# A change to a kernel

A Trainium2 kernel in raw Bass. Each change is traced through the code before it is run; then its result is given, and at the end why.

## The inputs

From the reference program:

~~~python
kernel_name = 'mk_flamingo_gated_d2_seqx_r8_8a2b3d'
~~~

The reference program's inputs, by name, type and shape:

~~~text
x: float32 [16, 64, 256]
ctx_1024: float32 [16, 64, 128]
mask_BxS2_bf1: bool [16, 64]
g_xattn: float32 [2]
g_ffn: float32 [2]
L0_xattn_Wq: float32 [256, 256]
L0_xattn_bq: float32 [256]
L0_xattn_Wk: float32 [128, 256]
L0_xattn_bk: float32 [256]
L0_xattn_Wv: float32 [128, 256]
L0_xattn_bv: float32 [256]
L0_xattn_Wkv_dca: float32 [128, 512]
L0_xattn_bkv_dca: float32 [512]
L0_xattn_qn_w: float32 [16]
L0_xattn_qn_b: float32 [16]
L0_xattn_kn_w: float32 [16]
L0_xattn_kn_b: float32 [16]
L0_xattn_kn_dca_w: float32 [16]
L0_xattn_kn_dca_b: float32 [16]
L0_xattn_Wo: float32 [256, 256]
L0_xattn_bo: float32 [256]
L0_ffn_gate_w: float32 [16, 256]
L0_ffn_Wg: float32 [16, 256, 64]
L0_ffn_Wu: float32 [16, 256, 64]
L0_ffn_Wd: float32 [16, 64, 256]
L0_ffn_sWg: float32 [256, 64]
L0_ffn_sWu: float32 [256, 64]
L0_ffn_sWd: float32 [64, 256]
L0_ffn_shared_gate_w: float32 [256, 1]
L1_xattn_Wq: float32 [256, 2048]
L1_xattn_Wk: float32 [128, 1024]
L1_xattn_Wv: float32 [128, 1024]
L1_xattn_Wo: float32 [2048, 256]
L1_ffn_lut: float32 [16]
L1_ffn_gate_idx: int32 [688, 256]
L1_ffn_up_idx: int32 [688, 256]
L1_ffn_down_idx: int32 [256, 688]
~~~

## The kernel

This version passes the check below. Parts that the changes do not touch are left out, as marked.

~~~python
from contextlib import ExitStack
import numpy as np
import concourse.bass as bass
from concourse import mybir
ALU = mybir.AluOpType
ACT = mybir.ActivationFunctionType
F32 = mybir.dt.float32
F32R = mybir.dt.float32r
BF16 = mybir.dt.bfloat16
I32 = mybir.dt.int32
U32 = mybir.dt.uint32
U8 = mybir.dt.uint8
AX = mybir.AxisListType.X
P = 128
B, S, D = 16, 64, 256
DV = 128
GROUPS = 4
TG = B * S // GROUPS
BG = TG // S
TILES = TG // P
DC = D // P
H0, HD0 = 16, 16
DCA = 16
MAIN = S - DCA
PARTS = ((0, MAIN), (MAIN, S))
# ... lines 26 to 30 left out
HALF = H1 // 2
PAIRS1 = HALF // 2
HG = H1 // GROUPS
INTER, LUT = 688, 16
FC = -(-INTER // P)
# ... lines 36 to 44 left out
NWA = 2 * DC * D + 4 * D
# ... lines 46 to 53 left out
        self.sem, self.per_group, self.n, self.base = sem, per_group, 0, 0
# ... lines 55 to 57 left out
    def up(self):
        self.n += 1
        return self.sem, 1
    def at(self, g, n):
        return self.sem, g * self.per_group + (n + self.base)
    def last(self, g):
        return self.at(g, self.n)
def build(nc, a):
    ctx = ExitStack()
    with ctx:
        def sb(name, shape, dt=F32):
            return ctx.enter_context(nc.sbuf_tensor(name, shape, dt))[:]
        def sem(name):
            return ctx.enter_context(nc.semaphore(name))
        def signals(phase, **per_group):
            return {k: Signal(sem(f"{phase}_{k}"), n) for k, n in per_group.items()}
        ps = ctx.enter_context(nc.psum_tensor("ps", [P, 8, 512], F32))[:]
# ... lines 75 to 78 left out
        ident, parity = const[:, 0:P], const[:, P:P + 2]
# ... lines 80 to 95 left out
        xT_hi = sb("xT_hi", [P, DC, TG], F32R)
        xT_lo = sb("xT_lo", [P, DC, TG], F32R)
        shared_r = sb("shared_r", [P, 2 * NWA], F32R)
        wB_hi = sb("wB_hi", [P, GROUPS * GB], F32R)
        wB_lo = sb("wB_lo", [P, GROUPS * GB], F32R)
        wS_hi = sb("wS_hi", [P, NWS], F32R)
# ... lines 102 to 108 stand in the diff
        wN_hi = sb("wN_hi", [P, H1, D], F32R)
        wN_lo = sb("wN_lo", [P, H1, D], F32R)
        work = sb("work", [P, 7800])
        workr = sb("workr", [P, 8 * TG + NSEL], F32R)
# ... lines 113 to 119 left out
        def split_tokens(v):
            return v.rearrange("p c n -> p (c n)")
        def bc_last(v, n):
            return v.unsqueeze(2).broadcast_to([v.shape[0], v.shape[1], n])
# ... lines 124 to 149 left out
        fg_hi, fu_hi, fd_hi = wF(wB_hi)
        fg_lo, fu_lo, fd_lo = wF(wB_lo)
        waited = sem("waited")
        const_in, gates_in, x0_in, x_in, ctxT_in, vec_in, lut_in, mask_in = (
            sem(n) for n in ("const_in", "gates_in", "x0_in", "x_in", "ctxT_in", "vec_in", "lut_in", "mask_in"))
        wA1_in, wA2_in, wS_in, sel_in, setup_pool, setup_act, setup_dve, out_done = (
            sem(n) for n in ("wA1_in", "wA2_in", "wS_in", "sel_in", "setup_pool", "setup_act", "setup_dve", "out_done"))
        ident_ready, mask_cleared = sem("ident_ready"), sem("mask_cleared")
# ... lines 158 to 168 stand in the diff
                     combT_done=1, combT_hi=1, combT_lo=1, gu_done=CH, tanh_ready=CH, h1=CH, h2=CH, bc_done=CH,
                     h3=CH, h_hi=CH, h_lo=CH, out_done=1, x_done=TILES, join_done=4, join_hi=4, join_lo=4)
        B_prep_in = sem("B_prep_in")
        C = signals("C", mask_ready=2, ctx_masked=TILES, cx_hi=1, cx_lo=1, q_done=2 * PAIRS1, q_ready=2 * PAIRS1,
                    scores_done=4, maxed=4, shifted=4, exp_ready=4, summed=4, recip_ready=4, probs_ready=4,
# ... lines 174 to 176 left out
        Dp = signals("D", gu_done=FC, tanh_ready=FC, h1=FC, h3=FC, h_hi=FC, h_lo=FC, out_done=1,
                     x_done=TILES)
        free_at_start = [s.start_at(n) for s, n in ((A["x_done"], 1), (Bp["x_done"], 1), (C["x_done"], 1),
                                                    (Dp["x_done"], 1), (Bp["join_lo"], 1), (Bp["h2"], 3), (Dp["h3"], 3))]
        def front_stats(dve, f, g):
            for t in range(TILES):
                nc.vector.bn_stats(stats[:, t, :], x[:, g * TILES + t, :]).then_inc(*front["stat"].up())
            for t in range(TILES):
                dve.wait_ge(*front["stat"].at(f, t + 1))
                dve.sem_inc(waited, 1)
                nc.vector.bn_aggr(mv[:, t, :], stats[:, t, :]).then_inc(*front["stat"].up())
            dve.wait_ge(*front["stat"].at(f, 4))
            nc.vector.tensor_scalar(ve, mv[:, :, 1], 1e-5, None, ALU.add).then_inc(*front["var_ready"].up())
# ... lines 190 to 197 left out
        def front_pool(pool, f):
            pool.wait_ge(*front["var_ready"].at(f, 1))
            nc.gpsimd.tensor_tensor(rstd, ve, expo, ALU.pow).then_inc(*front["rstd_ready"].up())
        def turn(src, to):
            for c in range(DC):
                for t in range(TILES):
                    last = nc.tensor.transpose(ps[:, to, c * TG + t * P:c * TG + (t + 1) * P],
                                               src[:, t, c * P:(c + 1) * P], ident)
            return last
# ... lines 207 to 218 stand in the diff
            pe.wait_ge(*front["lo_ready"].at(f, 1))
        def after(g):
            return (g + 1) % GROUPS
        def mm3(out, l_hi, l_lo, r_hi, r_lo, start, stop, loose=False):
            for i, (l, r) in enumerate(((l_hi, r_hi), (l_hi, r_lo), (l_lo, r_hi))):
                last = nc.tensor.matmul(out, l, r, start=start and i == 0, stop=stop and i == 2)
            return last
        take = carver(workA)
# ... lines 227 to 230 left out
        probs = take(TILES * 1024).rearrange("p (t k n) -> p t k n", t=TILES, n=S)
# ... lines 232 to 235 left out
        cols = take(NCOL)
        q_scale, q_shift = take(2), take(2)
        vnext = take(TILES * D).rearrange("p (t n) -> p t n", t=TILES)
        kx = take(DC * BG * PAIRS0 * S).rearrange("p (k a n) -> p k a n", a=PAIRS0, n=S)
# ... lines 240 to 249 stand in the diff
            pe.wait_ge(*A["ctx_hi"].at(n, 2))
            pe.wait_ge(*A["ctx_lo"].at(n, 2))
# ... lines 252 to 270 left out
        def pe_A_scores(pe, n, t):
            pe.wait_ge(*A["kT_ready"].at(n, 2 * PAIRS0))
            pe.wait_ge(*A["qx_ready"].at(n, 2))
            for c in range(DC):
                o = ps[:, 2 * t + c, :].rearrange("p (a b n) -> p a b n", a=PAIRS0, b=2)
# ... lines 276 to 283 stand in the diff
        def act_A_square(act, n):
            act.wait_ge(*A["kv_ready"].at(n, 4))
# ... lines 286 to 292 left out
        def act_A_qk(act, n):
            act.wait_ge(*A["qT_done"].at(n, 1))
            for h in range(2):
                nc.scalar.activation(qx[:, :, h, :], ps[:, 4, :].rearrange("p (k n) -> p k n", n=S), ACT.Identity,
                                     scale=q_scale[:, h:h + 1], bias=q_shift[:, h:h + 1]
# ... lines 298 to 374 left out
        def pe_A_out(pe, g):
            pe.wait_ge(*A["an_hi"].at(g, 1))
            pe.wait_ge(*A["an_lo"].at(g, 1))
            for t in range(TILES):
                for c in range(DC):
                    last = mm3(ps[:, 7, t * D:(t + 1) * D], aT_hi[:, c, t * P:(t + 1) * P],
# ... lines 381 to 389 stand in the diff
                           ).then_inc(*A["pT_ready"].up())
        def act_A_an(act, g):
            act.wait_ge(*A["pv_done"].at(g, 1))
            for b in range(2):
                for h in range(2):
                    src = ps[S * h:S * h + S, 6:8, :].rearrange("p t (k b h n) -> p (t k) b h n", b=2, h=2, n=HD0)
                    dst = an[S * b:S * b + S].rearrange("p t (k h n) -> p (t k) h n", k=8, h=2)
                    nc.scalar.copy(dst[:, :, h, :], src[:, :, b, h, :]).then_inc(*A["an_ready"].up())
        def act_A_upper(act, g):
            act.wait_ge(*A["anT_done"].at(g, 1))
            nc.scalar.copy(split_tokens(aT_hi), ps[:, 6, :]).then_inc(*A["an_hi"].up())
# ... lines 401 to 417 stand in the diff
                nc.vector.tensor_reduce(smA[:, t, 16 * i:16 * i + 16], probs[:, t, :, lo:hi], AX,
                                        ALU.add).then_inc(*A["summed"].up())
            dve.wait_ge(*A["summed"].at(g, 2 * t + 2))
            nc.vector.reciprocal(rcA[:, t, :], smA[:, t, :]).then_inc(*A["recip_ready"].up())
# ... lines 422 to 444 left out
        def pe_A_start(pe):
# ... lines 446 to 448 left out
            front_pe(pe, 1, 7)
            pe_A_turn(pe, 0)
# ... lines 451 to 460 stand in the diff
            pe_A_values(pe, g, 0)
            if more:
# ... lines 463 to 475 left out
            if more:
                pe_A_scores(pe, n, 1)
        def act_A_start(act):
            act_A_ctx(act, 0)
# ... lines 480 to 485 stand in the diff
            act_A_k(act, 0)
            act.wait_ge(wS_in, 16)
            nc.scalar.copy(wS_hi, stage[:, GB:GB + NWS]).then_inc(setup_act, 1)
            act.wait_ge(sel_in, 16)
            act.wait_ge(padded, 3)
            nc.scalar.copy(sel[0:E + 1].rearrange("p k n -> p (k n)"), stage[0:E + 1, 0:NSEL]).then_inc(setup_act, 1)
        def act_A(act, g, more, two_more):
# ... lines 493 to 508 stand in the diff
            if more:
                front_upper(act, g + 2, 1)
            act_A_an(act, g)
            act_A_upper(act, g)
        def dve_A_start(dve):
# ... lines 514 to 559 left out
            nc.vector.tensor_tensor(wS_lo, stage[:, GB:GB + NWS], wS_hi.bitcast(F32),
# ... lines 561 to 574 stand in the diff
            dve_A_sum(dve, g, 1)
            if more:
# ... lines 577 to 601 left out
        take = carver(work)
# ... lines 603 to 609 left out
        th, h1, h2, h3 = ([take(TG) for _ in range(3)] for _ in range(4))
        take_r = carver(workr)
        h_hi, h_lo = ([take_r(TG) for _ in range(3)] for _ in range(2))
# ... lines 613 to 620 left out
        JOIN = ((wM_hi, wM_lo), (wM_hi, wM_lo), (wN_hi, wN_lo), (wN_hi, wN_lo))
        def rows_B(k):
            return P if k < EC else F
        def gate_of(k):
            return ps[:, (3, 4, 1)[k % 3], 0:TG]
        def up_of(k):
            return ps[:, (3, 4, 1)[k % 3], TG:2 * TG]
# ... lines 628 to 638 left out
            def gate_up(k):
                pe.wait_ge(*Bp["h2"].at(g, k - 2))
                if k < EC:
                    col = slice(k % 2 * P, k % 2 * P + P)
                    for o, w_hi, w_lo in ((gate_of(k), eg_hi, eg_lo), (up_of(k), eu_hi, eu_lo)):
                        for c in range(DC):
                            last = mm3(o, w_hi[:, k // 2, c, col],
                                       w_lo[:, k // 2, c, col], xT_hi[:, c, :], xT_lo[:, c, :], c == 0, c == DC - 1)
                else:
                    for c in range(DC):
                        last = mm3(gate_of(k), sgu_hi[:, c, :], sgu_lo[:, c, :], xT_hi[:, c, :],
                                   xT_lo[:, c, :], c == 0, c == DC - 1)
                last.then_inc(*Bp["gu_done"].up())
# ... lines 652 to 657 left out
            def down(k):
                pe.wait_ge(*Bp["h_hi"].at(g, k + 1))
                pe.wait_ge(*Bp["h_lo"].at(g, k + 1))
                n = rows_B(k)
                d_hi, d_lo = (ed_hi[:, k // 2, k % 2, :], ed_lo[:, k // 2, k % 2, :]) if k < EC else (sd_hi, sd_lo)
                for t in range(TILES):
                    last = mm3(ps[:, 6 + t, 0:D], h_hi[k % 3][0:n, t * P:(t + 1) * P],
                               h_lo[k % 3][0:n, t * P:(t + 1) * P], d_hi, d_lo, k == 0, k == EC)
                return last
# ... lines 667 to 715 left out
            def tanh(k):
                act.wait_ge(*Bp["gu_done"].at(g, k + 1))
                n = rows_B(k)
                nc.scalar.activation(th[k % 3][0:n], gate_of(k)[0:n], ACT.Tanh,
                                     scale=0.5).then_inc(*Bp["tanh_ready"].up())
            def upper(k):
                act.wait_ge(*Bp["h3"].at(g, k + 1))
                n = rows_B(k)
                nc.scalar.copy(h_hi[k % 3][0:n], h3[k % 3][0:n]).then_inc(*Bp["h_hi"].up())
# ... lines 725 to 838 left out
        take = carver(work)
# ... lines 840 to 844 left out
        take_r = carver(workr)
        pT_hi, pT_lo = (take_r(TILES * 512).rearrange("p (t n) -> p t n", t=TILES) for _ in range(2))
        cx_hi, cx_lo = (take_r(TILES * DV).rearrange("p (t n) -> p t n", t=TILES) for _ in range(2))
        ident_r = take_r(P)
        neg_max = take_r(4 * 8).rearrange("p (s n) -> p s n", s=4)
        z_hi, z_lo = (shared_r[:, i * HALF * TG:(i + 1) * HALF * TG].rearrange("p (h n) -> p h n", h=HALF)
                      for i in range(2))
        idx = stage[:, 0:sum(ROUNDS)].bitcast(I32)
        TURNED = ((5, 0), (0, 5))
        def q_of(n):
# ... lines 855 to 861 stand in the diff
                return w[r][:, :, bass.ds(g * IG, IG)]
            return w[2][:, :, bass.ds(g * DG, DG)]
        def shape_r(v, r):
            return v.rearrange("p (c n) -> p c n", c=DC if r < 2 else FC)
# ... lines 866 to 879 left out
        def pe_C(pe, g, more):
# ... lines 881 to 911 left out
            def mix(u, t):
                n = u * BG + 2 * t
                if u == 0 and t == 0:
                    pe.wait_ge(*C["cx_lo"].at(g, 1))
                    pe.wait_ge(*C["q_ready"].at(g, 2 * PAIRS1))
                if t == 0:
                    pe.wait_ge(*C["pT_lo"].at(g, 2 * u + 2))
                if u:
                    pe.wait_ge(*C["z_lo"].at(g, n - 2))
                top, low = slice(0, S), slice(S, 2 * S)
                nc.tensor.matmul(z_of(n), cx_hi[top, t, :], pT_hi[top, t, :], start=True, stop=False)
                nc.tensor.matmul(z_of(n + 1), cx_hi[low, t, :], pT_hi[low, t, :], start=True, stop=False)
                nc.tensor.matmul(z_of(n), cx_hi[top, t, :], pT_lo[top, t, :], start=False, stop=False)
                nc.tensor.matmul(z_of(n + 1), cx_hi[low, t, :], pT_lo[low, t, :], start=False, stop=False)
                nc.tensor.matmul(z_of(n), cx_lo[top, t, :], pT_hi[top, t, :], start=False,
                                 stop=True).then_inc(*C["z_done"].up())
                nc.tensor.matmul(z_of(n + 1), cx_lo[low, t, :], pT_hi[low, t, :], start=False,
                                 stop=True).then_inc(*C["z_done"].up())
            def output(u, t, heads):
                if heads[0] == 0:
                    pe.wait_ge(*C["z_lo"].at(g, u * BG + 2 * t + 2))
                    if t == 0:
                        pe.wait_ge(*C["x_done"].at(g, u))
# ... lines 935 to 941 left out
            every, first, second = range(HALF), range(HALF // 2), range(HALF // 2, HALF)
# ... lines 943 to 960 left out
            output(0, 1, first)
            turn_probs(1, 0)
            turn_probs(1, 1)
            front_pe(pe, 9 + g, 3)
# ... lines 965 to 974 stand in the diff
            act.wait_ge(*C["q_done"].at(g, n + 1))
            nc.scalar.copy(qt[:, n % PAIRS1].rearrange("p b h n -> p h b n"),
                           q_of(n).rearrange("p (h b n) -> p h b n", h=2, b=BG)
# ... lines 978 to 985 left out
        def act_C(act, g, more):
            def exps(u, s):
# ... lines 988 to 990 left out
                nc.scalar.activation(split_tokens(pC[:, s]), ps[:, 3 + s, :], ACT.Exp,
                                     scale=HD1 ** -0.5).then_inc(*C["exp_ready"].up())
            def upper_probs(u):
                for s in range(2):
                    act.wait_ge(*C["pT_done"].at(g, 2 * u + s + 1))
                    dst = pT_hi.rearrange("p t (j n) -> p t j n", j=PAIRS1)[:, :, 2 * s:2 * s + 2, :]
                    nc.scalar.copy(dst.rearrange("p t j n -> p j t n"),
                                   ps[:, TURNED[u][s], :].rearrange("p (j t n) -> p j t n", j=2, t=2)
                                   ).then_inc(*C["pT_hi"].up())
            def upper_z(u, k):
                act.wait_ge(*C["z_done"].at(g, u * BG + k + 1))
                if u and k == 0:
                    act.wait_ge(*C["out_done"].at(g, 1))
                nc.scalar.copy(z_hi[:, :, k * S:(k + 1) * S],
                               z_of(u * BG + k).rearrange("p (h n) -> p h n", h=HALF)).then_inc(*C["z_hi"].up())
            def level1(r, steps):
                n = ROUNDS[r]
                act.wait_ge(*C["bits"].at(g, 4 * r + 1))
                for j in steps:
                    nc.scalar.activation(lev[:, j, 0:n], bits[:, 0, 0:n], ACT.Identity, scale=lut_step[:, j:j + 1],
                                         bias=lut[:, 2 * j:2 * j + 1]).then_inc(*C["level1"].up())
            def upper_decoded(r):
                act.wait_ge(*C["chosen"].at(g, 3 * r + 3))
                nc.scalar.copy(decoded((fg_hi, fu_hi, fd_hi), g, r), shape_r(lev[:, 0, 0:ROUNDS[r]], r)
                               ).then_inc(*C["dec_hi"].up())
# ... lines 1016 to 1029 left out
            upper_decoded(0)
            exps(1, 0)
            level1(1, (5, 6))
            exps(1, 1)
# ... lines 1034 to 1056 stand in the diff
                                    ).then_inc(*C["mask_ready"].up())
            nc.vector.tensor_copy(ctx_g, ctx_T[:, bass.ds(g * TG, TG)]).then_inc(*C["mask_ready"].up())
# ... lines 1059 to 1065 left out
        def dve_C(dve, g, more):
            def top(u, s):
# ... lines 1068 to 1070 left out
                nc.vector.tensor_reduce(neg_max[:, n, :], sc, AX, ALU.max, negate=True).then_inc(*C["maxed"].up())
            def sums(u, s):
                n = 2 * u + s
                dve.wait_ge(*C["exp_ready"].at(g, n + 1))
                nc.vector.tensor_reduce(smC[:, n, :], pC[:, s], AX, ALU.add).then_inc(*C["summed"].up())
                dve.wait_ge(*C["summed"].at(g, n + 1))
                nc.vector.reciprocal(rcC[:, n, :], smC[:, n, :]).then_inc(*C["recip_ready"].up())
            def lower_probs(u):
                for s in range(2):
                    dve.wait_ge(*C["pT_hi"].at(g, 2 * u + s + 1))
                    lo, hi = (v.rearrange("p t (j n) -> p t j n", j=PAIRS1)[:, :, 2 * s:2 * s + 2, :]
                              .rearrange("p t j n -> p j t n") for v in (pT_lo, pT_hi))
                    nc.vector.tensor_tensor(lo, ps[:, TURNED[u][s], :].rearrange("p (j t n) -> p j t n", j=2, t=2),
                                            hi.bitcast(F32), ALU.subtract).then_inc(*C["pT_lo"].up())
            def lower_z(u, k):
                dve.wait_ge(*C["z_hi"].at(g, u * BG + k + 1))
                nc.vector.tensor_tensor(z_lo[:, :, k * S:(k + 1) * S],
                                        z_of(u * BG + k).rearrange("p (h n) -> p h n", h=HALF),
                                        z_hi[:, :, k * S:(k + 1) * S].bitcast(F32),
                                        ALU.subtract).then_inc(*C["z_lo"].up())
            def add(u):
                dve.wait_ge(*C["out_done"].at(g, u + 1))
                if u:
                    dve.wait_ge(*C["x_done"].at(g, 1))
                xg = x[:, bass.ds(g * TILES, TILES), :]
                nc.vector.scalar_tensor_tensor(out=xg, in0=ps[:, 2, :].rearrange("p (t n) -> p t n", t=TILES),
                                               scalar=tg[:, 2:3], in1=xg, op0=ALU.mult,
                                               op1=ALU.add).then_inc(*C["x_done"].up())
            def take_bits(r, which):
                n, o = ROUNDS[r], sum(ROUNDS[:r])
                if r == 0 and which[0] == 0:
                    dve.wait_ge(C_idx_in, g * 16 + 16)
                elif which[0] == 0:
                    dve.wait_ge(*C["level1"].at(g, 8 * r))
                    dve.wait_ge(*C["chosen"].at(g, 3 * r))
                for bit in which:
                    nc.vector.tensor_scalar(bits[:, bit, 0:n], idx[:, o:o + n], 1 << bit, None,
                                            ALU.bitwise_and).then_inc(*C["bits"].up())
            def choose(r, steps):
                n = ROUNDS[r]
                dve.wait_ge(*C["level1"].at(g, 8 * r + 8))
                for i in steps:
                    step = 1 << i
                    left, right = (lev[:, k::2 * step, 0:n] for k in (0, step))
                    m = bits[:, i + 1:i + 2, 0:n].broadcast_to([P, 4 // step, n])
                    if i:
                        dve.wait_ge(*C["chosen"].at(g, 3 * r + i))
                    else:
                        dve.wait_ge(*C["bits"].at(g, 4 * r + 4))
                    dve.sem_inc(waited, 1)
                    nc.vector.copy_predicated(left, m, right).then_inc(*C["chosen"].up())
            every = (0, 1, 2, 3)
            top(0, 0)
            take_bits(0, every)
            top(0, 1)
            sums(0, 0)
# ... lines 1127 to 1132 stand in the diff
            choose(0, (2,))
            take_bits(1, (0,))
# ... lines 1135 to 1161 stand in the diff
                    n = 2 * u + s
                    pool.wait_ge(*C["recip_ready"].at(g, n + 1))
                    nc.gpsimd.tensor_tensor(pC[:, s], pC[:, s], bc_last(rcC[:, n, :], S),
                                            ALU.mult).then_inc(*C["probs_ready"].up())
            def level1(r, steps):
                n = ROUNDS[r]
                pool.wait_ge(*C["bits"].at(g, 4 * r + 1))
                if r and steps[0] == 0:
                    pool.wait_ge(*C["dec_lo"].at(g, r))
                pool.sem_inc(waited, 1)
                for j in steps:
                    nc.gpsimd.tensor_scalar(lev[:, j, 0:n], bits[:, 0, 0:n], lut_step[:, j:j + 1],
                                            lut[:, 2 * j:2 * j + 1], ALU.mult, ALU.add).then_inc(*C["level1"].up())
# ... lines 1175 to 1208 left out
        take = carver(work)
        fth, fh1, fh3 = ([take(TG) for _ in range(3)] for _ in range(3))
        take_r = carver(workr)
# ... lines 1212 to 1290 stand in the diff
                                        ALU.subtract).then_inc(*Dp["h_lo"].up())
        def sp_D(sp, g):
            sp.wait_ge(*Dp["x_done"].at(g, TILES))
# ... lines 1294 to 1297 left out
        def _(sp):
# ... lines 1299 to 1331 left out
        def _(pe):
# ... lines 1333 to 1344 left out
            pe.wait_ge(*Bp["x_done"].at(GROUPS, 0))
            pe.wait_ge(ident_ready, 1)
            pe_C_start(pe)
            with pe.Fori(0, GROUPS - 1) as g:
# ... lines 1349 to 1358 stand in the diff
            nc.scalar.copy(wA_hi[:, 0:NWC], stage[:, 0:NWC]).then_inc(wA_hi_ready, 1)
            act.wait_ge(wA2_in, 16)
            nc.scalar.copy(wA_hi[:, NWC:], stage[:, NWC:NWA]).then_inc(wA_hi_ready, 1)
# ... lines 1362 to 1375 left out
            act.wait_ge(*Bp["x_done"].at(GROUPS, 0))
            nc.scalar.copy(ident_r, ident).then_inc(ident_ready, 1)
            act_C_start(act)
# ... lines 1379 to 1388 stand in the diff
                dve.sem_inc(signal, n)
            dve_A_start(dve)
            with dve.Fori(0, GROUPS - 2) as g:
# ... lines 1392 to 1401 left out
            front_stats(dve, 9, 1)
            dve_C_context(dve, 0)
# ... lines 1404 to 1412 stand in the diff
            nc.gpsimd.memset(workAr[:, 0:4 * TG].bitcast(F32), 0.0).then_inc(setup_pool, 1)
            nc.gpsimd.memset(kx.rearrange("p k a n -> p (k a n)"), 0.0).then_inc(setup_pool, 1)
# ... lines 1415 to 1425 left out
            with pool.Fori(0, GROUPS) as g:
                pool_B(pool, g)
            pool.wait_ge(setup_dve, 6)
            pool.wait_ge(*Bp["x_done"].at(GROUPS, 0))
# ... lines 1430 to 1440 stand in the diff
    f = {}
    f["x"] = i["x"].reshape(GROUPS * TILES, P, D)
    c = i["ctx_1024"].reshape(B * S, DV)
# ... lines 1444 to 1473 left out
    up = [i[n].T.reshape(DC, P, GROUPS, IG).transpose(2, 1, 0, 3).reshape(GROUPS, P, -1)
          for n in ("L1_ffn_gate_idx", "L1_ffn_up_idx")]
# ... lines 1476 to 1506 left out
~~~

## The check

Each version is built for the chip and then run in the instruction-level simulator with its race detector on. The run must end, and the outputs must be finite and agree with the reference within bounds. A version can fail by a data race, a semaphore race, a deadlock, NaN or inf, wrong values, a read of memory that it has not written, or a refusal by the build. The simulator fills memory that was never written with NaN and refuses most reads of bytes that still belong to an earlier tile.

## Change 1, to the kernel above

~~~diff
--- before.py
+++ after.py
@@ -102,7 +102,7 @@
         wS_lo = sb("wS_lo", [P, NWS], F32R)
         stage = sb("stage", [P, GCW])
         with nc.sbuf_tensor("workA", [P, 13248], F32) as early, \
-                nc.sbuf_tensor("workAr", [P, 4 * TG + 2 * DC * TG], F32R) as early_r:
+                nc.sbuf_tensor("workAr", [P, 4 * TG + 2 * DC * TG + TILES * 32 + P], F32R) as early_r:
             workA, workAr = early[:], early_r[:]
         wM_hi = sb("wM_hi", [P, H1, D], F32R)
         wM_lo = sb("wM_lo", [P, H1, D], F32R)
@@ -158,11 +158,12 @@
         front = signals("front", stat=4, var_ready=1, rstd_ready=1, xn_ready=2, xT_done=1, hi_ready=1, lo_ready=1)
         A = signals("A", dve=4, act=1, ctx_hi=2, ctx_lo=2, kv_done=2, q_done=1, kv_ready=6, q_ready=1,
                     squared=1, grp_var=1, grp_guess=1, scaled=1, qT_done=2, kT_ready=2 * PAIRS0,
-                    qx_ready=2, scores_done=2, maxed=4, shifted=4, exp_ready=2, summed=4, recip_ready=2,
+                    qx_ready=2, scores_done=2, maxed=4, shifted=2, exp_ready=2, summed=4, recip_ready=2,
                     probs_ready=4, pT_done=2, pT_ready=2, pv_done=1, an_ready=4, anT_done=1, an_hi=1, an_lo=1,
                     o_done=1, o_biased=1, x_done=1, prep_hi=1, prep_lo=1)
         centred, wA_hi_ready, wA_lo_ready = sem("centred"), sem("wA_hi_ready"), sem("wA_lo_ready")
         A_prep_in = sem("A_prep_in")
+        ident_A_ready = sem("ident_A_ready")
         padded = sem("padded")
         CH = EC + 1
         Bp = signals("B", dve=12, logits_done=1, shifted=1, exp_ready=1, gate_ready=1, comb_ready=2,
@@ -207,12 +208,12 @@
         def front_pe(pe, f, to):
             pe.wait_ge(*front["xn_ready"].at(f, TILES))
             turn(xn, to).then_inc(*front["xT_done"].up())
-        def front_upper(act, f, to):
+        def front_upper(act, f, to, hi=xT_hi):
             act.wait_ge(*front["xT_done"].at(f, 1))
-            nc.scalar.copy(split_tokens(xT_hi), ps[:, to, :]).then_inc(*front["hi_ready"].up())
-        def front_lower(dve, f, to):
+            nc.scalar.copy(split_tokens(hi), ps[:, to, :]).then_inc(*front["hi_ready"].up())
+        def front_lower(dve, f, to, hi=xT_hi, lo=xT_lo):
             dve.wait_ge(*front["hi_ready"].at(f, 1))
-            nc.vector.tensor_tensor(split_tokens(xT_lo), ps[:, to, :], split_tokens(xT_hi).bitcast(F32),
+            nc.vector.tensor_tensor(split_tokens(lo), ps[:, to, :], split_tokens(hi).bitcast(F32),
                                     ALU.subtract).then_inc(*front["lo_ready"].up())
         def x_split(pe, f):
             pe.wait_ge(*front["hi_ready"].at(f, 1))
@@ -240,10 +241,12 @@
         qx = take(2 * DC * TG).rearrange("p (k h n) -> p k h n", h=2, n=S)
         an = take(TILES * D).rearrange("p (t n) -> p t n", t=TILES)
         gsum, gssq, gvar, gln, guess, gsq, gfix, grs = (take(64) for _ in range(8))
-        mxA, smA, rcA = (take(64).rearrange("p (t n) -> p t n", t=TILES) for _ in range(3))
+        smA, rcA = (take(64).rearrange("p (t n) -> p t n", t=TILES) for _ in range(2))
         take_r = carver(workAr)
         ctxm = [take_r(TG).rearrange("p (b n) -> p b n", b=BG) for _ in range(4)]
         aT_hi, aT_lo = (take_r(DC * TG).rearrange("p (c n) -> p c n", c=DC) for _ in range(2))
+        neg_maxA = take_r(TILES * 32).rearrange("p (t n) -> p t n", t=TILES)
+        ident_A = take_r(P)
         def ctx_rows(g, lo, hi):
             return ctx_T[:, bass.ds(g * TG, TG)].rearrange("p (b n) -> p b n", b=BG)[:, :, lo:hi]
         def pe_A_kv(pe, n):
@@ -276,8 +279,18 @@
                 for b in range(2):
                     k = c * BG + 2 * t + b
                     last = nc.tensor.matmul(o[:, :, b, :], qx[:, k].rearrange("p h n -> p (h n)"),
-                                            kx[:, k], start=True, stop=True)
+                                            kx[:, k], start=b == 0, stop=False,
+                                            skip_group_check=True)
             last.then_inc(*A["scores_done"].up())
+        def pe_A_shift(pe, g, t):
+            pe.wait_ge(*A["maxed"].at(g, 2 * t + 2))
+            for c in range(2):
+                o = ps[:, 2 * t + c, :].rearrange("p (k n) -> p k n", n=S)
+                for i, (lo, hi) in enumerate(PARTS):
+                    first = 16 * i + 8 * c
+                    last = nc.tensor.matmul(o[:, :, lo:hi], ident_A, bc_last(neg_maxA[:, t, first:first + 8], hi - lo),
+                                            start=False, stop=True, skip_group_check=True)
+            last.then_inc(*A["shifted"].up())
         def act_A_ctx(act, n):
             for i, (lo, hi) in enumerate(PARTS):
                 nc.scalar.copy(ctxm[2 * i][:, :, lo:hi], ctx_rows(n, lo, hi)).then_inc(*A["ctx_hi"].up())
@@ -381,9 +394,9 @@
                                aT_lo[:, c, t * P:(t + 1) * P], wo_hi[:, c, :], wo_lo[:, c, :], c == 0, c == DC - 1)
             last.then_inc(*A["o_done"].up())
         def act_A_exp(act, g, t):
-            act.wait_ge(*A["shifted"].at(g, 2 * t + 2))
-            v = split_tokens(probs[:, t])
-            nc.scalar.activation(v, v, ACT.Exp, scale=HD0 ** -0.5).then_inc(*A["exp_ready"].up())
+            act.wait_ge(*A["shifted"].at(g, t + 1))
+            nc.scalar.activation(split_tokens(probs[:, t]), split_tokens(ps[:, 2 * t:2 * t + 2, :]), ACT.Exp,
+                                 scale=HD0 ** -0.5).then_inc(*A["exp_ready"].up())
         def act_A_probs(act, g, t):
             act.wait_ge(*A["pT_done"].at(g, t + 1))
             nc.scalar.copy(split_tokens(pT[:, t]), split_tokens(ps[:, 2 * t:2 * t + 2, :])
@@ -401,17 +414,12 @@
         def act_A_prep(act, g):
             act.wait_ge(A_prep_in, g * 16 + 16)
             nc.scalar.copy(wB_hi[:, bass.ds(g * GB, GB)], stage[:, 0:GB]).then_inc(*A["prep_hi"].up())
-        def dve_A_shift(dve, g, t):
+        def dve_A_top(dve, g, t):
             dve.wait_ge(*A["scores_done"].at(g, t + 1))
             s = split_tokens(ps[:, 2 * t:2 * t + 2, :]).rearrange("p (k n) -> p k n", n=S)
             for i, (lo, hi) in enumerate(PARTS):
-                nc.vector.tensor_reduce(mxA[:, t, 16 * i:16 * i + 16], s[:, :, lo:hi], AX,
-                                        ALU.max).then_inc(*A["maxed"].up())
-            for i, (lo, hi) in enumerate(PARTS):
-                dve.wait_ge(*A["maxed"].at(g, 2 * t + i + 1))
-                nc.vector.tensor_tensor(probs[:, t, :, lo:hi], s[:, :, lo:hi],
-                                        bc_last(mxA[:, t, 16 * i:16 * i + 16], hi - lo),
-                                        ALU.subtract).then_inc(*A["shifted"].up())
+                nc.vector.tensor_reduce(neg_maxA[:, t, 16 * i:16 * i + 16], s[:, :, lo:hi], AX,
+                                        ALU.max, negate=True).then_inc(*A["maxed"].up())
         def dve_A_sum(dve, g, t):
             dve.wait_ge(*A["exp_ready"].at(g, t + 1))
             for i, (lo, hi) in enumerate(PARTS):
@@ -451,10 +459,13 @@
             for t in range(TILES):
                 pe_A_scores(pe, 0, t)
             pe_A_kv(pe, 1)
+            pe.wait_ge(ident_A_ready, 1)
         def pe_A(pe, g, more, two_more):
             n = g + 1
             if more:
                 pe_A_q(pe, n)
+            pe_A_shift(pe, g, 0)
+            pe_A_shift(pe, g, 1)
             pe_A_probs(pe, g, 0)
             if more:
                 pe.wait_ge(*A["q_ready"].at(n, 1))
@@ -480,6 +491,8 @@
             front_upper(act, 0, 7)
             act_A_square(act, 0)
             act_A_guess(act, 0)
+            act.wait_ge(const_in, 16)
+            nc.scalar.copy(ident_A, ident).then_inc(ident_A_ready, 1)
             front_upper(act, 1, 7)
             act_A_ctx(act, 1)
             act_A_qk(act, 0)
@@ -493,16 +506,14 @@
             n = g + 1
             act_A_prep(act, g)
             act_A_exp(act, g, 0)
+            act_A_exp(act, g, 1)
             if more:
                 act_A_square(act, n)
                 act_A_guess(act, n)
-            else:
-                act_A_exp(act, g, 1)
             if two_more:
                 act_A_ctx(act, g + 2)
             act_A_probs(act, g, 0)
             if more:
-                act_A_exp(act, g, 1)
                 act_A_qk(act, n)
                 act_A_k(act, n)
             act_A_probs(act, g, 1)
@@ -561,14 +572,14 @@
                                     ALU.subtract).then_inc(setup_dve, 1)
         def dve_A(dve, g, more, two_more):
             n = g + 1
-            dve_A_shift(dve, g, 0)
+            dve_A_top(dve, g, 0)
+            dve_A_top(dve, g, 1)
             if more:
                 dve_A_kv(dve, n)
                 dve_A_q(dve, n)
             dve_A_sum(dve, g, 0)
             if more:
                 dve_A_var(dve, n)
-            dve_A_shift(dve, g, 1)
             if more:
                 front_stats(dve, g + 2, (g + 2) % GROUPS)
                 dve_A_scale(dve, n)
@@ -855,7 +866,7 @@
             return ps[:, (1, 7)[n % 2], :]
         POOL_LEVEL1 = 5
         def z_of(n):
-            return ps[:, (6, 7, 1, 5, 6, 0, 5, 4)[n], :]
+            return ps[:, (6, 7, 1, 5, 6, 0, 5, 7)[n], :]
         ctx_g = stage[:, sum(ROUNDS):sum(ROUNDS) + TG]
         def decoded(w, g, r):
             if r < 2:
@@ -965,10 +976,13 @@
             output(0, 1, second)
             mix(1, 0)
             mix(1, 1)
-            if more:
-                x_split(pe, 9 + g)
+            x_split(pe, 9 + g)
+            if more:
                 for n in range(PAIRS1):
                     pe_C_query(pe, g + 1, n)
+            else:
+                pe_D_gate_up(pe, 0, 0)
+                pe_D_gate_up(pe, 0, 1)
             output(1, 0, every)
             output(1, 1, every)
         def act_C_query(act, g, n):
@@ -1034,23 +1048,33 @@
             level1(1, (7,))
             upper_probs(1)
             front_upper(act, 9 + g, 3)
-            upper_z(1, 0)
-            upper_z(1, 1)
-            upper_z(1, 2)
-            upper_z(1, 3)
-            if more:
+            if more:
+                upper_z(1, 0)
+                upper_z(1, 1)
+                upper_z(1, 2)
+                upper_z(1, 3)
+                upper_decoded(1)
                 act.wait_ge(*C["scores_done"].at(g, 3))
                 act_C_query(act, g + 1, 0)
+                level1(2, (5,))
                 act_C_query(act, g + 1, 1)
-            upper_decoded(1)
-            if more:
                 act.wait_ge(*C["scores_done"].at(g, 4))
+                level1(2, (6,))
                 act_C_query(act, g + 1, 2)
-            level1(2, (5, 6, 7))
-            if more:
+                level1(2, (7,))
                 act_C_query(act, g + 1, 3)
                 act_C_context(act, g + 1)
-            upper_decoded(2)
+                upper_decoded(2)
+            else:
+                for k in range(BG):
+                    upper_z(1, k)
+                act_D_tanh(act, 0, 0)
+                act_D_tanh(act, 0, 1)
+                upper_decoded(1)
+                act_D_upper(act, 0, 0)
+                act_D_upper(act, 0, 1)
+                level1(2, (5, 6, 7))
+                upper_decoded(2)
         def dve_C_context(dve, g):
             nc.vector.tensor_scalar(mask_rows[0:1], mask_row8[:, bass.ds(g * TG, TG)].unsqueeze(1)
                                     .broadcast_to([1, 2, TG]), -1.0, MASKED, ALU.add, ALU.mult
@@ -1127,6 +1151,8 @@
             front_norm(dve, 9 + g, after(g))
             sums(0, 1)
             choose(0, (0,))
+            if more:
+                front_stats(dve, 10 + g, after(g + 1))
             lower_probs(0)
             choose(0, (1,))
             top(1, 0)
@@ -1135,27 +1161,32 @@
             lower_z(0, 0)
             lower_z(0, 1)
             top(1, 1)
+            sums(1, 0)
             lower_z(0, 2)
             lower_z(0, 3)
-            sums(1, 0)
+            sums(1, 1)
             take_bits(1, (1, 2, 3))
-            sums(1, 1)
-            choose(1, (0,))
             lower_probs(1)
             front_lower(dve, 9 + g, 3)
-            lower_z(1, 0)
-            lower_z(1, 1)
-            lower_z(1, 2)
-            lower_z(1, 3)
+            if more:
+                choose(1, (0, 1, 2))
+                take_bits(2, (0,))
+            for k in range(BG):
+                lower_z(1, k)
             add(0)
-            choose(1, (1, 2))
-            take_bits(2, every)
-            if more:
-                front_stats(dve, 10 + g, after(g + 1))
+            if more:
+                take_bits(2, (1, 2, 3))
                 dve_C_context(dve, g + 1)
-            choose(2, (0, 1, 2))
-            add(1)
-            dve.wait_ge(*C["x_done"].at(g, 2))
+                choose(2, (0, 1, 2))
+                add(1)
+                dve.wait_ge(*C["x_done"].at(g, 2))
+            else:
+                dve_D_hidden(dve, 0, 0)
+                choose(1, (0, 1, 2))
+                dve_D_hidden(dve, 0, 1)
+                take_bits(2, every)
+                add(1)
+                choose(2, (0, 1, 2))
         def pool_C(pool, g):
             def scale(u):
                 for s in range(2):
@@ -1212,79 +1243,96 @@
         fh_hi, fh_lo = ([take_r(TG) for _ in range(3)] for _ in range(2))
         def rows_D(k):
             return P if k < FC - 1 else FLAST
+        xT_odd = [shared_r[:, i * DC * TG:(i + 1) * DC * TG].rearrange("p (c n) -> p c n", c=DC) for i in range(2)]
+        def xT_D(g):
+            return (xT_odd if g % 2 else (xT_hi, xT_lo))
+        def pe_D_gate_up(pe, g, k):
+            hi, lo = xT_D(g)
+            pe.wait_ge(*Dp["h3"].at(g, k - 2))
+            for o, w_hi, w_lo in ((gate_of(k), fg_hi, fg_lo), (up_of(k), fu_hi, fu_lo)):
+                for c in range(DC):
+                    last = mm3(o, w_hi[:, c, k * P:(k + 1) * P],
+                               w_lo[:, c, k * P:(k + 1) * P], hi[:, c, :], lo[:, c, :], c == 0, c == DC - 1)
+            last.then_inc(*Dp["gu_done"].up())
+        def pe_D_down(pe, g, k):
+            n = rows_D(k)
+            if k == 0:
+                pe.wait_ge(*Dp["x_done"].at(g, 0))
+            pe.wait_ge(*Dp["h_hi"].at(g, k + 1))
+            pe.wait_ge(*Dp["h_lo"].at(g, k + 1))
+            for t in range(TILES):
+                last = mm3(ps[:, 6 + t, 0:D], fh_hi[k % 3][0:n, t * P:(t + 1) * P],
+                           fh_lo[k % 3][0:n, t * P:(t + 1) * P], fd_hi[0:n, k, :], fd_lo[0:n, k, :],
+                           k == 0, k == FC - 1)
+            if k == FC - 1:
+                last.then_inc(*Dp["out_done"].up())
         def pe_D(pe, g, more):
-            x_split(pe, 12 + g)
-            def gate_up(k):
-                pe.wait_ge(*Dp["h3"].at(g, k - 2))
-                for o, w_hi, w_lo in ((gate_of(k), fg_hi, fg_lo), (up_of(k), fu_hi, fu_lo)):
-                    for c in range(DC):
-                        last = mm3(o, w_hi[:, c, k * P:(k + 1) * P],
-                                   w_lo[:, c, k * P:(k + 1) * P], xT_hi[:, c, :], xT_lo[:, c, :], c == 0, c == DC - 1)
-                last.then_inc(*Dp["gu_done"].up())
-            def down(k):
-                n = rows_D(k)
-                if k == 0:
-                    pe.wait_ge(*Dp["x_done"].at(g, 0))
-                pe.wait_ge(*Dp["h_hi"].at(g, k + 1))
-                pe.wait_ge(*Dp["h_lo"].at(g, k + 1))
-                for t in range(TILES):
-                    last = mm3(ps[:, 6 + t, 0:D], fh_hi[k % 3][0:n, t * P:(t + 1) * P],
-                               fh_lo[k % 3][0:n, t * P:(t + 1) * P], fd_hi[0:n, k, :], fd_lo[0:n, k, :],
-                               k == 0, k == FC - 1)
-                return last
-            gate_up(0)
-            gate_up(1)
             for k in range(2, FC):
-                gate_up(k)
+                pe_D_gate_up(pe, g, k)
+                pe_D_down(pe, g, k - 2)
+                if more and k == FC - 2:
+                    front_pe(pe, 13 + g, 0)
+            if more:
+                x_split(pe, 13 + g)
+                pe_D_gate_up(pe, g + 1, 0)
+            pe_D_down(pe, g, FC - 2)
+            if more:
+                pe_D_gate_up(pe, g + 1, 1)
+            pe_D_down(pe, g, FC - 1)
+        def act_D_tanh(act, g, k):
+            n = rows_D(k)
+            act.wait_ge(*Dp["gu_done"].at(g, k + 1))
+            nc.scalar.activation(fth[k % 3][0:n], gate_of(k)[0:n], ACT.Tanh,
+                                 scale=0.5).then_inc(*Dp["tanh_ready"].up())
+        def act_D_upper(act, g, k):
+            n = rows_D(k)
+            act.wait_ge(*Dp["h3"].at(g, k + 1))
+            nc.scalar.copy(fh_hi[k % 3][0:n], fh3[k % 3][0:n]).then_inc(*Dp["h_hi"].up())
+        def act_D(act, g, more):
+            for k in range(2, FC):
+                act_D_tanh(act, g, k)
+                if k > 2:
+                    act_D_upper(act, g, k - 1)
+                if more and k == FC - 2:
+                    front_upper(act, 13 + g, 0, xT_D(g + 1)[0])
+            if more:
+                act_D_tanh(act, g + 1, 0)
+            act_D_upper(act, g, FC - 1)
+            if more:
+                act_D_upper(act, g + 1, 0)
+                act_D_tanh(act, g + 1, 1)
+                act_D_upper(act, g + 1, 1)
+        def dve_D_hidden(dve, g, k):
+            n = rows_D(k)
+            dve.wait_ge(*Dp["tanh_ready"].at(g, k + 1))
+            nc.vector.scalar_tensor_tensor(out=fh1[k % 3][0:n], in0=fth[k % 3][0:n], scalar=1.0,
+                                           in1=gate_of(k)[0:n], op0=ALU.add,
+                                           op1=ALU.mult).then_inc(*Dp["h1"].up())
+            dve.wait_ge(*Dp["h1"].at(g, k + 1))
+            nc.vector.scalar_tensor_tensor(out=fh3[k % 3][0:n], in0=fh1[k % 3][0:n], scalar=0.5,
+                                           in1=up_of(k)[0:n], op0=ALU.mult,
+                                           op1=ALU.mult).then_inc(*Dp["h3"].up())
+        def dve_D(dve, g, more):
+            if more:
+                front_stats(dve, 13 + g, g + 1)
+            for k in range(2, FC):
                 if more and k == FC - 1:
-                    front_pe(pe, 13 + g, 0)
-                down(k - 2)
-            down(FC - 2)
-            down(FC - 1).then_inc(*Dp["out_done"].up())
-        def act_D(act, g, more):
-            def tanh(k):
-                n = rows_D(k)
-                act.wait_ge(*Dp["gu_done"].at(g, k + 1))
-                nc.scalar.activation(fth[k % 3][0:n], gate_of(k)[0:n], ACT.Tanh,
-                                     scale=0.5).then_inc(*Dp["tanh_ready"].up())
-            def upper(k):
-                n = rows_D(k)
-                act.wait_ge(*Dp["h3"].at(g, k + 1))
-                nc.scalar.copy(fh_hi[k % 3][0:n], fh3[k % 3][0:n]).then_inc(*Dp["h_hi"].up())
-            tanh(0)
-            for k in range(1, FC):
-                tanh(k)
-                upper(k - 1)
-            if more:
-                front_upper(act, 13 + g, 0)
-            upper(FC - 1)
-        def dve_D(dve, g, more):
-            for k in range(FC):
+                    front_lower(dve, 13 + g, 0, *xT_D(g + 1))
+                dve_D_hidden(dve, g, k)
                 if more and k == 2:
-                    front_stats(dve, 13 + g, g + 1)
-                if more and k == 3:
                     front_norm(dve, 13 + g, g + 1)
-                n = rows_D(k)
-                dve.wait_ge(*Dp["tanh_ready"].at(g, k + 1))
-                nc.vector.scalar_tensor_tensor(out=fh1[k % 3][0:n], in0=fth[k % 3][0:n], scalar=1.0,
-                                               in1=gate_of(k)[0:n], op0=ALU.add,
-                                               op1=ALU.mult).then_inc(*Dp["h1"].up())
-                dve.wait_ge(*Dp["h1"].at(g, k + 1))
-                nc.vector.scalar_tensor_tensor(out=fh3[k % 3][0:n], in0=fh1[k % 3][0:n], scalar=0.5,
-                                               in1=up_of(k)[0:n], op0=ALU.mult,
-                                               op1=ALU.mult).then_inc(*Dp["h3"].up())
-            if more:
-                front_lower(dve, 13 + g, 0)
+            if more:
+                dve_D_hidden(dve, g + 1, 0)
+                dve_D_hidden(dve, g + 1, 1)
             dve.wait_ge(*Dp["out_done"].at(g, 1))
             for t in range(TILES):
                 xt = x[:, g * TILES + t, :]
                 nc.vector.scalar_tensor_tensor(out=xt, in0=ps[:, 6 + t, 0:D], scalar=tg[:, 3:4], in1=xt,
                                                op0=ALU.mult, op1=ALU.add).then_inc(*Dp["x_done"].up())
-            dve.wait_ge(*Dp["x_done"].at(g, TILES))
         def pool_D(pool, g, more):
+            if more:
+                front_pool(pool, 13 + g)
             for k in range(FC):
-                if more and k == 2:
-                    front_pool(pool, 13 + g)
                 n = rows_D(k)
                 pool.wait_ge(*Dp["h_hi"].at(g, k + 1))
                 nc.gpsimd.tensor_tensor(fh_lo[k % 3][0:n], fh3[k % 3][0:n], fh_hi[k % 3][0:n].bitcast(F32),
@@ -1349,10 +1397,8 @@
                 pe_C(pe, g, True)
             pe_C(pe, GROUPS - 1, False)
             pe.wait_ge(*C["dec_lo"].at(GROUPS, 0))
-            pe.wait_ge(*C["x_done"].at(GROUPS, 0))
-            with pe.Fori(0, GROUPS - 1) as g:
-                pe_D(pe, g, True)
-            pe_D(pe, GROUPS - 1, False)
+            for g in range(GROUPS):
+                pe_D(pe, g, g + 1 < GROUPS)
         @block.scalar
         def _(act):
             act.wait_ge(centred, 3)
@@ -1379,10 +1425,8 @@
             with act.Fori(0, GROUPS - 1) as g:
                 act_C(act, g, True)
             act_C(act, GROUPS - 1, False)
-            act.wait_ge(*C["x_done"].at(GROUPS, 0))
-            with act.Fori(0, GROUPS - 1) as g:
-                act_D(act, g, True)
-            act_D(act, GROUPS - 1, False)
+            for g in range(GROUPS):
+                act_D(act, g, g + 1 < GROUPS)
         @block.vector
         def _(dve):
             for signal, n in free_at_start:
@@ -1404,9 +1448,8 @@
             with dve.Fori(0, GROUPS - 1) as g:
                 dve_C(dve, g, True)
             dve_C(dve, GROUPS - 1, False)
-            with dve.Fori(0, GROUPS - 1) as g:
-                dve_D(dve, g, True)
-            dve_D(dve, GROUPS - 1, False)
+            for g in range(GROUPS):
+                dve_D(dve, g, g + 1 < GROUPS)
         @block.gpsimd
         def _(pool):
             nc.gpsimd.memset(expo, -0.5).then_inc(setup_pool, 1)
@@ -1430,11 +1473,9 @@
             with pool.Fori(0, GROUPS - 1) as g:
                 pool_C(pool, g)
             pool_C(pool, GROUPS - 1)
-            pool.wait_ge(*C["x_done"].at(GROUPS, 0))
-            with pool.Fori(0, GROUPS - 1) as g:
-                pool_D(pool, g, True)
-            pool_D(pool, GROUPS - 1, False)
-        for name, phase, times in (("A", A, 3), ("B", Bp, 1), ("C", C, 2), ("D", Dp, 2)):
+            for g in range(GROUPS):
+                pool_D(pool, g, g + 1 < GROUPS)
+        for name, phase, times in (("A", A, 3), ("B", Bp, 1), ("C", C, 2), ("D", Dp, GROUPS)):
             for key, s in phase.items():
                 assert s.n == times * s.per_group, (name, key, s.n, s.per_group)
 def laid_out(i):
~~~

### Trace

1. The diff, in order.
- `workAr` grows by `TILES * 32 + P` = 192 words; A `shifted` falls from 4 to 2; `ident_A_ready` is new; `front_upper`/`front_lower` take optional targets.
- `mxA` goes; `neg_maxA` and `ident_A` (F32R) are carved from `workAr`. Scores use `start=b == 0, stop=False`; `pe_A_shift` adds the negated maximum in banks 2t and 2t+1.
- `act_A_exp` reads PSUM; `dve_A_top` replaces `dve_A_shift`; phase A orders move on PE, ACT and DVE.
- `z_of(7)` moves from bank 4 to bank 7.
- In C, `x_split` is unconditional, the last group starts phase D's chunks 0 and 1, and ACT and DVE work is reordered.
- D is unrolled and interleaved across groups; odd groups use `xT_odd` in `shared_r`; several `x_done` waits go; D's count becomes `GROUPS` times.

2. Space and carving. TG = 256, TILES = 2, DC = 2. The old size 4·256 + 2·2·256 = 2048 words becomes 2240. New carves: 2·32 + 128 = 192, so the fit is exact. `early` and `early_r` end before wM and wN are allocated, and 13248 + 2240 = 15488 words is below the 4·16·256 = 16384 of those four (16 heads, because `z_of` splits 512 into HALF × 64). No growth of the total follows.

3. Phase A bits. Does b=1 without `start` add to stale data? The Trainium skill's PSUM page says that a `first_mm` matmul clears bits over the whole bank and written quadrants, and that a later matmul overwrites where bits are clear. b=0 clears all 512 columns and sets its own; b=1 overwrites the rest. `pe_A_shift` then finds every bit set and adds. Its columns are k 8c..8c+7 with 0:48 and 48:64; the maxima sit at 16i + 8c. For c=1, i=1 that is 24:32, inside 32. Indices agree.

4. Phase A order. `dve_A_top` increments `maxed` twice per tile; the shift waits 2t+2. The shift increments `shifted` once per tile; exp waits t+1, matching per_group 2. DVE tops tiles 0 and 1 on `scores_done` alone, so the PE shifts do not need later DVE work. The reuse of `neg_maxA` in group g+1 follows `scores_done` of g+1, issued after the shifts of g, and matmuls complete in program order. `probs[:, 1]` is overwritten by exp after the new scores, which PE issues after the old transposes. `pe_A_q`'s waits are left out, but it already stood ahead of `pe_A_probs`.

5. `ident_A`: ACT waits `const_in` 16, copies, increments; PE executes `pe.wait_ge(ident_A_ready, 1)` before the first shift. ACT's preceding work does not need the end of `pe_A_start`. Written before read.

6. Bank 7 in phase C. `q_of(n)` is `ps[:, (1, 7)[n % 2], :]`. The new map gives z banks (6, 7, 1, 5) for u=0 and (6, 0, 5, 7) for u=1. With `more`, PE issues `mix(1, 1)` (z 6 in bank 5, z 7 in bank 7), `x_split(pe, 9 + g)`, then `pe_C_query(pe, g + 1, n)` for n = 0..3: banks 1, 7, 1, 7. Only afterwards come `output(1, 0, every)` and `output(1, 1, every)`, which wait on `z_lo`. Does query 1 write bank 7 before z 7 has been copied out?

7. Waits on that path. `x_split` waits `hi_ready` and `lo_ready` of front 9+g. ACT runs `front_upper(act, 9 + g, 3)` before `upper_z(1, 0..3)`. DVE runs `front_lower(dve, 9 + g, 3)`, then with `more` `choose(1, (0, 1, 2))` and `take_bits(2, (0,))`, and only then `lower_z(1, k)`. Both signals therefore arrive ahead of any read of bank 7 by `upper_z(1, 3)` or `lower_z(1, 3)`.

8. Could the query's own double-buffer wait close it? The body of `pe_C_query` is left out. A wait on `q_ready` two queries earlier would, for n=1, refer to group g's completed count, already passed at `mix(0, 0)` by `q_ready` at 2·PAIRS1. That does not involve z 7. `mix` itself uses `q_ready` to hand banks 1 and 7 from queries to z, yet no printed line hands bank 7 back from z 7 to queries.

9. Old map for contrast: banks 1 and 7 held z 2 and z 1, whose `z_lo` PE had already waited on in `output(0, 0/1)`; bank 4 is not a query bank. So the old placement needed no further wait, and the move removed that separation. In the first loop trip, g=0: the query for group 1, n=1, may start while ACT is still waiting for or copying z 7. Its `start` overwrites z 7, and PE writing while ACT or DVE reads bank 7 is a PSUM collision by the same PSUM page.

10. Is ACT's query copy a brake? `act_C_query(act, g + 1, 1)` follows `upper_z` on ACT, but it drains the query result; it does not hold PE's write of query 1. For n=2, a reuse wait would be behind it, and n=1 has none printed.

11. Last group. No query follows, so no query can overwrite z 7 in bank 7 there. Gate chunks 0 and 1 use banks 3 and 4; bank 3 was handed over by `x_split`, and bank 4 no longer holds z 7. Chunks 0 and 1 read columns 0:256 of the decoded weights; group 3 writes 516:688 (IG = 172). No overlap of columns.

12. Early D buffers. `fth` and `fh3` lie at the start of `work`; C's layout of `work` is left out, so overlap with `lev` or `bits` stays undecided. `fh_hi` lies over `pT_hi`, last read by `mix(1, 1)`, ahead of gate chunk 0 on PE. D counts: gate chunks 0 and 1 are traced once in C plus three times in D, four in all, matching `GROUPS`. `Dp["h3"].at(0, -2)` is 1 after the start of 3.

13. Ranking. The certain-looking fault on printed lines is bank 7 between z 7's readers and query 1 of the next group, met in the first C trip. It would also spoil values, but the race detector should report it first. The unseen body of `pe_C_query` is the remaining doubt. The forecast is a data race in PSUM bank 7.

Verdict before the run: it fails with a data race (chance of passing: 20 in 100).

### Result

The version failed with a data race.

~~~text
PsumBankConflict: PSUM bank conflict (core 0): Activation READ(ps) and the earlier PE WRITE(ps) both use PSUM bank 7, partitions 0-31, and nothing orders them: the earlier instruction is PE instruction #1466 and engine Activation is only synchronized with PE instructions through #1448.
Prior Instruction I-1249 :  PE Matmult out=[dt.float32@ps_set+3584:[[4096, 128], [1, 256]]] in=[dt.float32r@xT_hi_set+256:[[512, 128], [1, 256]], dt.float32r@wM_lo_set+640:[[4096, 128], [1, 128]]] start_tensor_calc=False stop_tensor_calc=True tile_size=(128, 128) tile_position=(0, 0) 
Current Instruction I-2542 : ACT TensorCopy wait:S[C_z_done]>=R[Activation_tmp_2469] out=[dt.float32r@shared_r_set+192:[[4096, 128], [256, 8], [1, 64]]] in=[dt.float32@ps_set+3584:[[4096, 128], [1, 512]]]  update:S[C_z_hi]++1
~~~

## Trying a fix

Steps 6 to 9 found it. PE instruction #1466 (I-1249) is the query writing bank 7 (offset 3584); I-2542 is ACT's copy of z 7 (`shared_r_set+192`, k = 3). PE must await `C["z_lo"]` at 8, the last reader, before query 1.

~~~diff
--- before.py
+++ after.py
@@ -980,4 +980,6 @@
             if more:
                 for n in range(PAIRS1):
+                    if n == 1:
+                        pe.wait_ge(*C["z_lo"].at(g, 2 * BG))
                     pe_C_query(pe, g + 1, n)
             else:
~~~

The eighth `z_lo` follows ACT's and DVE's reads of z 7, so query 1 finds bank 7 free. No count or space changes. No deadlock shows: `mix(1, 1)` and query 0 are issued before the wait, and neither `upper_z(1, 3)` nor `lower_z(1, 3)` needs query 1. What remains is a fault hidden behind this one, chiefly phase D's early `fth`, `fh1` and `fh3` over the unprinted C layout of `work`. A pass is more likely than not. Chance of passing: 73 in 100.

The patched version passed the check.

The pass confirms that the wait on the eighth `z_lo` orders query 1 after both readers of z 7; the patched version was not run on a chip. It cures the fault and keeps every part of the change. It gives up the overlap of queries 1 to 3 with the last z copies. By the printed lines, issuing them after `output(1, 1, every)`, which waits for the same count, would also order them; that was not run. Naming #1466 a query rests on the left-out `pe_C_query`, but the message's operands, `xT_hi` and `wM_lo`, and its bank fit the queries that use bank 7, of which query 1 is the first, and no other printed PE write after `mix(1, 1)`. The feared overlap in `work` did not fail the check.

## Why change 1 failed

The deciding rule, from the Trainium skill's PSUM page and the message, is that accesses by two engines to one bank and quadrant must be ordered. ACT's wait on `z_done` covers PE's work up to z 7's last matmul, not a later PE write. Before the change z 7 lay in bank 4, which no query uses. A chip could be harmed: accesses that overlap in time raise `PSUM_COLLISION`, and a query that writes before the copies destroys z 7 (not run).

The trace in hindsight. Step 6 decided it by setting `z_of(7)` beside `q_of(1)`; step 9 named the lost separation correctly.

Step 7 is false in part: "Both signals therefore arrive ahead of any read of bank 7 by `upper_z(1, 3)` or `lower_z(1, 3)`". `hi_ready` does, on ACT's own queue, but `lo_ready` comes from DVE, and nothing printed makes `upper_z(1, 3)` wait for it. The race remains either way, because nothing makes the query follow the reads.

Steps 8 and 10 reasoned about waits in the left-out `pe_C_query`. The message settles that none orders this pair. Step 11 did not say what orders the earlier groups' decoded columns before chunks 0 and 1. The patched version keeps that code, and the buffer layout whose overlap step 12 left undecided, and passed the check.

To carry over. When a PSUM result is moved to another bank, list the bank's other users on every engine. Find what orders the earlier ones before the result is written, and what orders each later writer after the result's last reader, be it a wait right before the writer or one further ahead in its queue, for loop trips and the last trip separately.
